# A change to a kernel

A Trainium2 kernel in raw Bass. Each change is traced through the code before it is run; then its result is given, and at the end why.

## The kernel

This version passes the check below. Parts that the changes do not touch are left out, as marked.

~~~python
from contextlib import ExitStack
import concourse.bass as bass
from concourse import mybir
from concourse.alu_op_type import AluOpType as ALU
F32 = mybir.dt.float32
BF16 = mybir.dt.bfloat16
F16 = mybir.dt.float16
I32 = mybir.dt.int32
F32R = mybir.dt.float32r
ACT = mybir.ActivationFunctionType
AX = mybir.AxisListType
P = 128
# ... lines 13 to 15 left out
def build(nc, x, ctx_in, Wq, bq, Wk, bk, Wv, bv, Wo, bo, Wg, Wu, Wd, out):
    B, LQ, D = x.shape
    _, LK, DC = ctx_in.shape
    E, _, F = Wg.shape
    H = 16
    DH = D // H
    SCALE = float(DH) ** -0.5
    T = LQ // P
    NT = B * T
    R = 4
    J = H // R
    PAIRS = H // 2
    VC = 2 * DH + 2
    CB = 512 // LQ
    NC = B // CB
# ... lines 31 to 35 left out
    with ExitStack() as es:
# ... lines 37 to 44 left out
        wv_sb = sb("wv_sb", [DC + 1, D])
        wo_sb = sb("wo_sb", [P, D])
# ... lines 47 to 54 left out
        ident = sb("ident", [P, P])
        k_mask = sb("k_mask", [P, J])
        ones3 = sb("ones3", [3, P])
        half_c = sb("half_c", [P, 4])
        silu_c = sb("silu_c", [P, 4])
        bqs = sb("bqs", [P, 1])
        stats = sb("stats", [P, NT, 6])
        mv = sb("mv", [P, NT, 2])
        rstd = sb("rstd", [P, NT])
        vare = sb("vare", [P, NT])
        xn = sb("xn", [P, 8, D])
        xnT = [sb(f"xnT{i}", [P, CH]) for i in range(2)]
        xbo = x_sb
        x1 = x_sb
        xh = sb("xh", [P, NC, CH], F16)
        xl = sb("xl", [P, NC, CH], F16)
        ctxT = sb("ctxT", [DC + 1, B, 2, LK])
        q_hi = sb("q_hi", [P, B - CB, LQ], F32R)
        q_lo = sb("q_lo", [P, B - CB, LQ], F32R)
        q_all = w16[:, :, :, :].rearrange("p m e f -> p (m e f)").bitcast(F32R)[:, 0:R * (B - CB) * LQ].rearrange(
            "p (r b q) -> p r b q", r=R, b=B - CB)
        k_rows = sb("k_rows", [P, R, B, LK], F32R)
        v_res = sb("v_res", [P, B, PAIRS, DH])
        v_part = [sb(f"v_part{n}", [P, B, PAIRS, VC], BF16) for n in range(3)]
        q_op = sb("q_op", [P, 2, R, LQ], F32R)
        k_op = [sb(f"k_op{i}", [P, R, J * LK], F32R) for i in range(2)]
        nmax = [sb(f"nmax{i}", [P, 2, T, J]) for i in range(2)]
        nmax_parts = [sb(f"nmax_parts{i}", [P, 2, T, 32]) for i in range(2)]
        prob = [sb(f"prob{i}", [P, 4, LQ]) for i in range(2)]
        p_hi = [sb(f"p_hi{i}", [P, 4, LQ], F16) for i in range(2)]
        p_lo = [sb(f"p_lo{i}", [P, 4, LQ], F16) for i in range(2)]
        rsum = sb("rsum", [P, T, PAIRS, 2])
        o_sb = sb("o_sb", [P, T, H, DH])
        oT = sb("oT", [P, LQ])
        wmaxe = sb("wmaxe", [P, 3, E])
# ... lines 90 to 96 left out
        hh = [p_hi[i // 2][:, 2 * (i % 2):2 * (i % 2) + 2, :].rearrange("p r q -> p (r q)") for i in range(4)]
        hl = [p_lo[i // 2][:, 2 * (i % 2):2 * (i % 2) + 2, :].rearrange("p r q -> p (r q)") for i in range(4)]
        yT = v_res[:, :, :, :].rearrange("p b r d -> p (b r d)")
# ... lines 100 to 106 stand in the diff
        U = 2 * B
        s_x = [sem(f"x_loaded{c}") for c in range(NC)]
        s_bo, s_rep = sem("bo_loaded"), sem("weight_columns_repeated")
        s_wsc = sem("weights_scaled")
        s_wme = sem("expert_weight_max")
        s_qall = [sem(f"query_rows_loaded{c}") for c in range(1, NC)]
        s_ctx, s_wq, s_small = sem("ctx_loaded"), sem("wq_loaded"), sem("small_loaded")
        s_w = [sem(f"ffn_weights_loaded{n}") for n in range(E // 2)]
        s_ident, s_cst, s_pset, s_vset, s_mask = (sem("identity_set"), sem("constants_set"), sem("operands_cleared"), sem("ones_set"),
                                                  sem("mask_set"))
        s_bq_ps, s_bqr, s_wv, s_wo = sem("bq_in_psum"), sem("bq_loaded"), sem("wv_loaded"), sem("wo_loaded")
        s_ctxT_ps, s_ctxT, s_kT_ps, s_v_ps = sem("ctxT_in_psum"), sem("ctxT_copied"), sem("kT_in_psum"), sem("v_in_psum")
        s_kh, s_kl = sem("k_hi_ready"), sem("k_lo_ready")
# ... lines 120 to 124 left out
        s_qop = [[sem(f"q_operand_loaded{i}_{h}") for h in range(2)] for i in range(2)]
# ... lines 126 to 128 left out
        s_st_ps, s_p, s_ph, s_pl = sem("shifted_in_psum"), sem("prob_ready"), sem("prob_hi"), sem("prob_lo")
        s_o_ps, s_rs, s_o = sem("out_in_psum"), sem("sums_inverted"), sem("out_normed")
        s_oT_ps, s_oT, s_wo_ps, s_x1 = sem("oT_in_psum"), sem("oT_copied"), sem("wo_in_psum"), sem("x1_ready")
        s_wmax, s_wmT_ps, s_wm1, s_wd = sem("weight_max"), sem("weight_maxT_in_psum"), sem("weight_max_all"), sem("weight_max_diag")
        s_wb_ps, s_fac = sem("weight_max_in_psum"), sem("factors")
        s_wh, s_wl = sem("weights_hi"), sem("weights_lo")
        s_st2, s_mv2, s_ve2, s_rstd2, s_xn2 = sem("ln2_stats"), sem("ln2_mean_var"), sem("ln2_var_eps"), sem("ln2_rstd"), sem("ln2_rows")
# ... lines 136 to 147 left out
        def _(sp):
# ... lines 149 to 197 left out
            for c in range(2, NC):
                sp.wait_ge(s_qall[c - 1], 16 * 2 * R)
            with sp.Fori(2, B // 2) as n:
                chunk_operands(n * 2)
            for c in range(NC):
                sp.wait_ge(s_y, c + 1)
                sp.dma_start(out_view[:, CB * c:CB * c + CB],
                             y_sb[c % 2].rearrange("p (b t d) -> p b t d", b=CB, t=T)).then_inc(s_out[c % 2], 16)
            for i in range(2):
                sp.wait_ge(s_out[i], 16 * NC // 2)
        @block.gpsimd
        def _(pool):
            pool.memset(ident[:, :], 0.0).then_inc(s_cst, 1)
# ... lines 211 to 213 left out
            pool.memset(half_c[:, :], -0.5).then_inc(s_cst, 1)
# ... lines 215 to 220 left out
            def root(c):
                pool.wait_ge(s_ve, c + 1)
                pool.tensor_tensor(rstd[:, 4 * c:4 * c + 4], vare[:, 4 * c:4 * c + 4], half_c[:, :], ALU.pow).then_inc(s_rstd, 1)
            def add_bo(c):
                pool.wait_ge(s_xn, 4 * c + 4)
                pool.tensor_tensor(xbo[:, 4 * c:4 * c + 4, :], x_sb[:, 4 * c:4 * c + 4, :],
                                   bo_sb[:, :].unsqueeze(1).to_broadcast([P, 4, D]), ALU.add).then_inc(s_xbo, 1)
            for c in range(NC):
                root(c)
            pool.wait_ge(s_bo, 16)
            for c in range(NC):
                add_bo(c)
            def prob_low(u, h, reuse):
                pool.wait_ge(s_ph, u + 1)
                if reuse:
                    pool.wait_ge(s_o_ps, u - 1)
                pool.tensor_tensor(p_lo[h][:, :, :], prob[h][:, :, :], p_hi[h][:, :, :], ALU.subtract).then_inc(s_pl, 1)
            def key_operand(u, b, i, h):
                pool.wait_ge(s_st_ps, u - 3)
                pool.tensor_tensor(k_op[i][:, 2 * h:2 * h + 2, :].rearrange("p r (j k) -> p r j k", j=J),
                                   k_rows[:, 2 * h:2 * h + 2, bass.ds(b, 1), :].bitcast(F32).to_broadcast([P, 2, J, LK]),
                                   k_mask[:, :].unsqueeze(1).unsqueeze(3).to_broadcast([P, 2, J, LK]), ALU.mult).then_inc(s_kop, 1)
            for u in range(4):
                prob_low(u, u % 2, u >= 2)
# ... lines 245 to 252 stand in the diff
                pool.tensor_tensor(rstd[:, 4 * c:4 * c + 4], vare[:, 4 * c:4 * c + 4], half_c[:, :], ALU.pow).then_inc(s_rstd2, 1)
            def weights_low(e):
                for m in range(3):
                    pool.wait_ge(s_wh, e * 3 + (m + 1))
                    pool.tensor_tensor(w16[:, 3 + m, bass.ds(e, 1), :], w32[:, m, bass.ds(e, 1), :], w16[:, m, bass.ds(e, 1), :],
                                       ALU.subtract).then_inc(s_wl, 1)
# ... lines 259 to 270 stand in the diff
            nc.scalar.activation(silu_c[:, :], half_c[:, :], ACT.Exp).then_inc(s_table, 1)
            act.wait_ge(s_ctxT_ps, 1)
            for m in range(2):
                nc.scalar.copy(ctxT[0:DC, :, m, :], ps[0:DC, 7, :].rearrange("p (b k) -> p b k", k=LK)).then_inc(s_ctxT, 1)
            act.wait_ge(s_wq, 16)
            nc.scalar.mul(w_op[:, :, :, :], wq_sb[:, :].rearrange("p (r a d) -> p r a d", r=R, a=1).to_broadcast([P, R, 3, 32]), SCALE).then_inc(s_bqs, 1)
            def key_high(r):
# ... lines 278 to 280 left out
                nc.scalar.copy(k_rows[0:3 * 32, r, :, :], ps[0:3 * 32, r, :].rearrange("p (b k) -> p b k", k=LK)).then_inc(s_kh, 1)
            def rows_T(c):
                act.wait_ge(s_xnT_ps, c + 1)
                nc.scalar.copy(xnT[c % 2][:, :], ps[:, XT_BANK[c], :]).then_inc(s_xnT, 1)
            def query_high(c):
                act.wait_ge(s_q_ps, R + c)
                nc.scalar.activation(q_hi[:, CB * (c - 1):CB * c, :], ps[:, Q_BANK[R + c - 1], :].rearrange("p (b q) -> p b q", q=LQ),
                                     ACT.Identity, bias=bqs[:, 0:1]).then_inc(s_qh, 1)
            def first_query_high(r):
                act.wait_ge(s_q_ps, r + 1)
                nc.scalar.activation(q_op[0:3 * 32, :, r, :], ps[0:3 * 32, Q_BANK[r], :].rearrange("p (b q) -> p b q", q=LQ),
# ... lines 292 to 294 left out
            nc.scalar.mul(bq_op[0:3 * 32, :], ps[0:3 * 32, 4, 0:R], SCALE).then_inc(s_bqs, 1)
            key_high(1)
            rows_T(0)
            nc.scalar.mul(bqs[:, :], bq_sb[:, :], SCALE).then_inc(s_bqs, 1)
            act.wait_ge(s_bqs, 2)
            nc.scalar.mul(wq_sb[:, :], wq_sb[:, :], SCALE).then_inc(s_bqs, 1)
            key_high(2)
            key_high(3)
            act.wait_ge(s_bqs, 4)
            for r in range(R):
                first_query_high(r)
            rows_T(1)
            act.wait_ge(s_v_ps, 1)
            act.wait_ge(s_pset, 4)
            for n in range(2):
                for j in range(2):
                    half = slice(LK * j, LK * j + LK)
                    nc.scalar.copy(v_part[0][half, 4 * n:4 * n + 4, :, DH * j:DH * j + DH].rearrange("p b r d -> p (b r) d"),
                                   ps[half, 2 + n, :].rearrange("p (r j d) -> p r j d", j=2, d=DH)[:, :, j, :]).then_inc(s_v1, 1)
            query_high(1)
            rows_T(2)
            query_high(2)
            act.wait_ge(s_vr, 4)
            for j in range(2):
                half = slice(LK * j, LK * j + LK)
                nc.scalar.copy(v_part[1][half, :, :, DH * j:DH * j + DH].rearrange("p b r d -> p (b r) d"),
                               v_res[half, :, :, :].rearrange("p b r d -> p (b r) d")).then_inc(s_v2, 1)
            def shift_rows(u, i, h):
                act.wait_ge(s_nmT_ps, u + 1)
                nc.scalar.copy(q_op[3 * 32:P, i, 2 * h:2 * h + 2, :],
                               ps[0:32, 2 * h, :].rearrange("p (r q) -> p r q", r=2)).then_inc(s_nmT, 1)
            shift_rows(0, 0, 0)
            rows_T(3)
            query_high(3)
            def exps(u, h, reuse):
                act.wait_ge(s_st_ps, u + 1)
                if reuse:
                    act.wait_ge(s_pl, u - 1)
                nc.scalar.activation(prob[h][:, :, :], ps[:, ST_BANK:ST_BANK + 2, :].rearrange("p r (t q) -> p (r t) q", t=2),
                                     ACT.Exp).then_inc(s_p, 1)
            def high_part(u, h, reuse):
                act.wait_ge(s_p, u + 1)
# ... lines 337 to 352 stand in the diff
            for u in range(4):
                slot(u, u // 2, u, u)
# ... lines 355 to 375 stand in the diff
            def high(i, u):
                act.wait_ge(s_h, i + 1)
                nc.scalar.copy(hh[u], h32[u]).then_inc(s_hh, 1)
            def body(e, fresh, split=False):
                for u in range(FT):
                    i = e * FT + u
# ... lines 382 to 387 stand in the diff
                        high(i - 1, (u - 1) % 4)
# ... lines 389 to 404 stand in the diff
        @block.vector
        def _(dve):
            nc.vector.memset(ctxT[DC:DC + 1, :, :, :], 1.0).then_inc(s_vset, 1)
            nc.vector.memset(ones3[:, :], 1.0).then_inc(s_vset, 1)
            dve.wait_ge(s_ident, 1)
            nc.vector.tensor_copy(ident_op[:, :, :, :], ident[:, :].rearrange("p (r a d) -> p r a d", r=R, a=1).to_broadcast([P, R, 3, 32])).then_inc(s_rep, 1)
            nc.vector.tensor_reduce(k_mask[0:3 * 32, :], ident[0:3 * 32, :].rearrange("p (a j d) -> p j a d", j=J, d=DH), AX.XY, ALU.add).then_inc(s_mask, 1)
            nc.vector.tensor_reduce(k_mask[3 * 32:P, :], ident[3 * 32:P, :].rearrange("p (n c) -> p c n", c=J), AX.X, ALU.add).then_inc(s_mask, 1)
            def norm_stats(c):
# ... lines 414 to 416 left out
                for t in range(4 * c, 4 * c + 4):
                    dve.wait_ge(s_st, t + 1)
                    nc.vector.bn_aggr(mv[:, t, :], stats[:, t, :]).then_inc(s_mv, 1)
                dve.wait_ge(s_mv, 4 * c + 4)
                nc.vector.tensor_scalar(vare[:, 4 * c:4 * c + 4], mv[:, 4 * c:4 * c + 4, 1], EPS, None, ALU.add).then_inc(s_ve, 1)
            def norm_rows(c):
# ... lines 423 to 425 left out
                for t in range(4 * c, 4 * c + 4):
                    nc.vector.tensor_scalar(xn[:, t % 8, :], x_sb[:, t, :], mv[:, t, 0:1], rstd[:, t:t + 1], ALU.subtract, ALU.mult).then_inc(s_xn, 1)
            def key_low(r):
                dve.wait_ge(s_kh, r + 1)
                nc.vector.tensor_tensor(k_rows[64:96, r, :, :], ps[64:96, r, :].rearrange("p (b k) -> p b k", k=LK),
                                        k_rows[64:96, r, :, :].bitcast(F32), ALU.subtract).then_inc(s_kl, 1)
            def first_query_low(r):
                dve.wait_ge(s_qh, r + 1)
                nc.vector.scalar_tensor_tensor(out=q_op[32:64, :, r, :], in0=ps[32:64, Q_BANK[r], :].rearrange("p (b q) -> p b q", q=LQ),
                                               scalar=bq_op[32:64, r:r + 1], in1=q_op[32:64, :, r, :].bitcast(F32),
                                               op0=ALU.add, op1=ALU.subtract).then_inc(s_ql, 1)
            def query_low(c):
                dve.wait_ge(s_qh, R + c)
                nc.vector.scalar_tensor_tensor(out=q_lo[:, CB * (c - 1):CB * c, :], in0=ps[:, Q_BANK[R + c - 1], :].rearrange("p (b q) -> p b q", q=LQ),
                                               scalar=bqs[:, 0:1], in1=q_hi[:, CB * (c - 1):CB * c, :].bitcast(F32),
                                               op0=ALU.add, op1=ALU.subtract).then_inc(s_ql, 1)
            def key_operand(u, b, i, h, reuse):
                if reuse:
                    dve.wait_ge(s_st_ps, u - 3)
                nc.vector.tensor_tensor(k_op[i][:, 2 * h:2 * h + 2, :].rearrange("p r (j k) -> p r j k", j=J),
                                        k_rows[:, 2 * h:2 * h + 2, bass.ds(b, 1), :].bitcast(F32).to_broadcast([P, 2, J, LK]),
                                        k_mask[:, :].unsqueeze(1).unsqueeze(3).to_broadcast([P, 2, J, LK]), ALU.mult).then_inc(s_kop, 1)
            def value_residue():
                dve.wait_ge(s_v1, 4)
                for n in range(2):
                    for j in range(2):
                        half = slice(LK * j, LK * j + LK)
                        nc.vector.tensor_tensor(v_res[half, 4 * n:4 * n + 4, :, :].rearrange("p b r d -> p (b r) d"),
                                                ps[half, 2 + n, :].rearrange("p (r j d) -> p r j d", j=2, d=DH)[:, :, j, :],
                                                v_part[0][half, 4 * n:4 * n + 4, :, DH * j:DH * j + DH].rearrange("p b r d -> p (b r) d"),
                                                ALU.subtract).then_inc(s_vr, 1)
            def value_last():
                dve.wait_ge(s_v2, 2)
                for j in range(2):
                    half = slice(LK * j, LK * j + LK)
                    nc.vector.tensor_tensor(v_part[2][half, :, :, DH * j:DH * j + DH].rearrange("p b r d -> p (b r) d"),
                                            v_res[half, :, :, :].rearrange("p b r d -> p (b r) d"),
                                            v_part[1][half, :, :, DH * j:DH * j + DH].rearrange("p b r d -> p (b r) d"),
                                            ALU.subtract).then_inc(s_v3, 1)
            def row_max(u, h):
                dve.wait_ge(s_s_ps, u + 1)
                nc.vector.tensor_reduce(nmax[h][:, :, :, :], ps[:, 2 * h:2 * h + 2, :].rearrange("p r (t j k) -> p (r t j) k", t=T, j=J),
                                        AX.X, ALU.max, negate=True).then_inc(s_nm, 1)
                dve.wait_ge(s_nm, u + 1)
                hi, lo = nmax_parts[h][:, :, :, 0:J], nmax_parts[h][:, :, :, J:2 * J]
# ... lines 471 to 488 stand in the diff
            def weights_low0():
                for m in range(3):
                    dve.wait_ge(s_wh, m + 1)
                    nc.vector.tensor_tensor(w16[:, 3 + m, 0, :], w32[:, m, 0, :], w16[:, m, 0, :], ALU.subtract).then_inc(s_wl, 1)
            def norm2(c):
                dve.wait_ge(s_x1, CB * (c + 1))
                for t in range(4):
                    nc.vector.bn_stats(stats[:, t, :], x1[:, c * 4 + t, :]).then_inc(s_st2, 1)
                dve.wait_ge(s_st2, c * 4 + 4)
                for t in range(4):
                    nc.vector.bn_aggr(mv[:, t, :], stats[:, t, :]).then_inc(s_mv2, 1)
                dve.wait_ge(s_mv2, c * 4 + 4)
                nc.vector.tensor_scalar(vare[:, 4 * c:4 * c + 4], mv[:, 0:4, 1], EPS, None, ALU.add).then_inc(s_ve2, 1)
                if c > 0:
                    dve.wait_ge(s_x2_ps, c)
            def norm2_rows(c):
                dve.wait_ge(s_rstd2, c + 1)
                for t in range(4):
                    nc.vector.tensor_scalar(xn[:, t, :], x1[:, c * 4 + t, :], mv[:, t, 0:1], rstd[:, c * 4 + t:c * 4 + t + 1],
                                            ALU.subtract, ALU.mult).then_inc(s_xn2, 1)
            def rows_low(c):
                dve.wait_ge(s_xh, c + 1)
                nc.vector.scalar_tensor_tensor(out=xl[:, c, :], in0=ps[:, X2_BANK[c], :], scalar=X_SCALE,
                                               in1=xh[:, c, :], op0=ALU.mult, op1=ALU.subtract).then_inc(s_xl, 1)
            def weights_max(e):
# ... lines 514 to 527 stand in the diff
            dve.wait_ge(s_pset, 4)
            for j in range(2):
                nc.vector.memset(v_part[0][LK * j:LK * j + LK, :, :, 2 * DH + j], 1.0).then_inc(s_vset, 1)
# ... lines 531 to 539 left out
            dve.wait_ge(s_kl, R)
            key_operand(0, 0, 0, 0, False)
# ... lines 542 to 544 left out
            key_operand(1, 0, 0, 1, False)
# ... lines 546 to 549 left out
            row_max(0, 0)
# ... lines 551 to 553 left out
            row_max(1, 1)
            query_low(2)
            value_last()
# ... lines 557 to 581 stand in the diff
            dve.wait_ge(s_wm1, 1)
            nc.vector.tensor_scalar(wmaxd[:, 0:3], ident[0:3, 0:3], wmaxd[:, 3:4], None, ALU.mult).then_inc(s_wd, 1)
            dve.wait_ge(s_wb_ps, 1)
            nc.vector.tensor_scalar(wmax[:, :], ps[:, 0, LQ:LQ + 3], 1e-30, 1e30, ALU.max, ALU.min).then_inc(s_wm1, 1)
            dve.wait_ge(s_wm1, 2)
            nc.vector.tensor_scalar(wexp[:, :].bitcast(I32), wmax[:, :].bitcast(I32), 0x7F800000, None, ALU.bitwise_and).then_inc(s_wm1, 1)
            dve.wait_ge(s_wm1, 3)
            nc.vector.reciprocal(fac[:, 4:7], wexp[:, :]).then_inc(s_wm1, 1)
            dve.wait_ge(s_wm1, 4)
            nc.vector.tensor_scalar(wscale[:, :], fac[:, 4:7], W_TOP, None, ALU.mult).then_inc(s_wm1, 1)
            nc.vector.tensor_scalar(fac[:, 0:1], wexp[:, 0:1], 1.0 / (W_TOP * X_SCALE), None, ALU.mult).then_inc(s_wm1, 1)
            nc.vector.tensor_scalar(fac[:, 1:2], fac[:, 4:5], 0.5 / (W_TOP * X_SCALE), None, ALU.mult).then_inc(s_wm1, 1)
            nc.vector.tensor_scalar(fac[:, 3:4], wexp[:, 0:1], wexp[:, 1:2], 2.0 / W_TOP, ALU.mult, ALU.mult).then_inc(s_wm1, 1)
# ... lines 595 to 607 stand in the diff
                nc.vector.scalar_tensor_tensor(out=h32[u], in0=ps[:, 2 + u % 2, :], scalar=fac[:, 1:2],
                                               in1=sg[u], op0=ALU.mult, op1=ALU.mult).then_inc(s_h, 1)
            def low(i, u):
                dve.wait_ge(s_hh, i + 1)
                nc.vector.tensor_tensor(hl[u], h32[u], hh[u], ALU.subtract).then_inc(s_hl, 1)
            def y_out(c):
                dve.wait_ge(s_d, (c + 1) * (E * FT))
                if c > 0:
                    dve.wait_ge(s_y_ps, c)
                nc.vector.tensor_scalar(yT, ps[:, 4, :], fac[:, 2:3], None, ALU.mult).then_inc(s_yT, 1)
            def y_add(c):
# ... lines 619 to 621 left out
                nc.vector.tensor_tensor(y_sb[c % 2].rearrange("p (t d) -> p t d", d=D), ps[:, 6, :].rearrange("p (t d) -> p t d", d=D),
                                        x1[:, 4 * c:4 * c + 4, :], ALU.add).then_inc(s_y, 1)
            def body(e, fresh=False, c=None, split=False):
                for u in range(FT):
# ... lines 626 to 654 stand in the diff
            y_add(NC - 1)
        @block.tensor
        def _(pe):
            pe.wait_ge(s_ident, 1)
            def warm(count):
                for _ in range(count):
                    nc.tensor.transpose(ps[:, 5, 0:P], ident[:, :], ident[:, :])
            warm(12)
            pe.wait_ge(s_ctx, 16)
            for n in range(KT_TILES):
                mm = nc.tensor.transpose(ps[0:DC, 7, P * n:P * n + P], ctx_sb[:, n, :], ident[:, :])
            mm.then_inc(s_ctxT_ps, 1)
            warm(7)
            def bias_rows():
                pe.wait_ge(s_bqr, 16)
                for r in range(R):
                    mm = nc.tensor.matmul(ps[0:3 * 32, 4, r:r + 1], ident_op[:, r, :, :].rearrange("p a d -> p (a d)"), bq_sb[:, :], start=True, stop=True)
                mm.then_inc(s_bq_ps, 1)
            def keys(r):
                nc.tensor.matmul(ps[0:3 * 32, r, :], wk_op[:, r, :, :].rearrange("p a d -> p (a d)"), ctxT[:, :, 0, :], start=True, stop=True).then_inc(s_kT_ps, 1)
            def rows_T(c):
                pe.wait_ge(s_xn, 4 * c + 4)
                for t in range(4):
                    mm = nc.tensor.transpose(ps[:, XT_BANK[c], P * t:P * t + P], xn[:, (4 * c + t) % 8, :], ident[:, :])
                mm.then_inc(s_xnT_ps, 1)
            def first_queries(r):
                nc.tensor.matmul(ps[0:3 * 32, Q_BANK[r], :], w_op[:, r, :, :].rearrange("p a d -> p (a d)"), xnT[0][:, :], start=True, stop=True).then_inc(s_q_ps, 1)
            def queries(c):
                pe.wait_ge(s_xnT, c + 1)
                nc.tensor.matmul(ps[:, Q_BANK[R + c - 1], :], wq_sb[:, :], xnT[c % 2][:, :], start=True, stop=True).then_inc(s_q_ps, 1)
            def scores(u, i, h, reuse):
                pe.wait_ge(s_kop, u + 1)
                if reuse:
                    pe.wait_ge(s_nmT, u - 1)
                for t in range(T):
                    for r in range(2):
                        mm = nc.tensor.matmul(ps[:, 2 * h + r, J * LK * t:J * LK * (t + 1)], q_op[0:3 * 32, i, 2 * h + r, P * t:P * t + P],
                                              k_op[i][0:3 * 32, 2 * h + r, :], start=True, stop=True)
                mm.then_inc(s_s_ps, 1)
            def maxima_T(u, h):
                pe.wait_ge(s_nml, u + 1)
                for r in range(2):
                    for t in range(T):
                        mm = nc.tensor.transpose(ps[0:32, 2 * h, LQ * r + P * t:LQ * r + P * t + P], nmax_parts[h][:, r, t, :], ident[:, :])
                mm.then_inc(s_nmT_ps, 1)
            def shifted(u, i, h, reuse):
                pe.wait_ge(s_nmT, u + 1)
                if reuse:
                    pe.wait_ge(s_p, u)
                for r in range(2):
                    for t in range(2):
# ... lines 706 to 734 stand in the diff
                for t in range(4):
# ... lines 736 to 756 stand in the diff
            keys(0)
            bias_rows()
            keys(1)
            rows_T(0)
            keys(2)
            keys(3)
            pe.wait_ge(s_xnT, 1)
            pe.wait_ge(s_bqs, 2)
            for r in range(R):
                first_queries(r)
            pe.wait_ge(s_ql, 1)
            rows_T(1)
            pe.wait_ge(s_ql, 2)
            pe.wait_ge(s_bqs, 4)
            queries(1)
            scores(0, 0, 0, False)
            pe.wait_ge(s_kl, R)
            pe.wait_ge(s_wv, 32)
            for b in range(B):
                mm = nc.tensor.matmul(ps[:, 2 + b // 4, P * (b % 4):P * (b % 4) + P], ctxT[:, b, :, :].rearrange("p m k -> p (m k)"),
                                      wv_sb[:, :], start=True, stop=True)
            mm.then_inc(s_v_ps, 1)
            pe.wait_ge(s_ql, R)
            rows_T(2)
            queries(2)
            pe.wait_ge(s_vr, 4)
            scores(1, 0, 1, False)
            maxima_T(0, 0)
            rows_T(3)
            pe.wait_ge(s_ql, R + 1)
            queries(3)
# ... lines 788 to 793 stand in the diff
                slot(u, u // 2, u, u, 0)
            with pe.Fori(1, U // 4 - 1) as n:
                for v in range(4):
                    slot(n * 4 + v, n * 2 + v // 2, v, 4 + v, n)
            slot(U - 4, B - 2, 0, U - 4, U // 4 - 1)
            slot(U - 3, B - 2, 1, U - 3, U // 4 - 1)
# ... lines 800 to 811 stand in the diff
                nc.tensor.matmul(dst, ws_hi, hi, start=start, stop=False)
                nc.tensor.matmul(dst, ws_hi, lo, start=False, stop=False)
                return nc.tensor.matmul(dst, ws_lo, hi, start=False, stop=stop)
            def gate_up(i, c, e, u, fresh, arriving):
                if arriving:
                    pe.wait_ge(s_wl, e * 3 + 1)
                if not fresh:
# ... lines 819 to 821 left out
                if arriving:
                    pe.wait_ge(s_wl, e * 3 + 2)
                if not fresh:
# ... lines 825 to 829 left out
            def body(c, e, first=False, arriving=False):
                fresh = c == 0 and first
# ... lines 832 to 837 stand in the diff
                    else:
                        if first and u == 2 and c > 0:
                            pe.wait_ge(s_yT, c)
                        if arriving and u == 2:
                            pe.wait_ge(s_wl, e * 3 + 3)
                        down(i - 2, e, u - 2, first and u == 2, False)
            def rows_back(c):
# ... lines 845 to 847 left out
                for t in range(4):
                    mm = nc.tensor.transpose(ps[:, 6, P * t:P * t + P], yT[:, P * t:P * t + P], ident[:, :])
                mm.then_inc(s_y_ps, 1)
            pe.wait_ge(s_xl, 1)
            for c in range(NC):
                if c > 0:
# ... lines 854 to 866 stand in the diff
            down(last - 1, E - 1, 3, False, True)
            rows_back(NC - 1)
# ... lines 869 to 884 left out
~~~

## The check

Each version is built for the chip and then run in the instruction-level simulator with its race detector on. The run must end, and the outputs must be finite and agree with the reference within bounds. A version can fail by a data race, a semaphore race, a deadlock, NaN or inf, wrong values, a read of memory that it has not written, or a refusal by the build. The simulator fills memory that was never written with NaN and refuses most reads of bytes that still belong to an earlier tile.

## Change 1, to the kernel above

~~~diff
--- before.py
+++ after.py
@@ -100,7 +100,8 @@
         y_sb = [sb("y_sb", [P, CH])[:, :], xn[:, 4:8, :].rearrange("p t d -> p (t d)")]
         ps = es.enter_context(nc.psum_tensor("ps", [P, 8, 512], F32))
         s_table = sem("table_loaded")
-        ST_BANK, O_BANK, OT_BANK = 4, 6, 7
+        E_MID = E // 2
+        ST_BANK, O_BANK = 4, 6
         XT_BANK = (6, 4, 6, 4)
         Q_BANK = (4, 5, 7, 6, 5, 7, 5)
         X2_BANK = (1, 5, 5, 5)
@@ -245,8 +246,8 @@
             pool.wait_ge(s_kop, 8)
             with pool.Fori(1, U // 4 - 1) as n:
                 for v in range(4):
+                    key_operand(n * 4 + (v + 4), n * 2 + (v // 2 + 2), v // 2, v % 2)
                     prob_low(n * 4 + v, v % 2, True)
-                    key_operand(n * 4 + (v + 4), n * 2 + (v // 2 + 2), v // 2, v % 2)
             prob_low(U - 4, 0, True)
             def root2(c):
                 pool.wait_ge(s_ve2, c + 1)
@@ -259,12 +260,20 @@
             root2(0)
             for u in range(U - 3, U):
                 prob_low(u, u % 2, True)
-            weights_low(1)
+            def rows2(c):
+                pool.wait_ge(s_rstd2, c + 1)
+                for t in range(4):
+                    pool.tensor_scalar(xn[:, t, :], x1[:, c * 4 + t, :], mv[:, t, 0:1], rstd[:, c * 4 + t:c * 4 + t + 1],
+                                       ALU.subtract, ALU.mult).then_inc(s_xn2, 1)
+            with pool.Fori(1, E_MID + 1) as e:
+                weights_low(e)
             root2(1)
-            with pool.Fori(2, E) as e:
+            rows2(1)
+            with pool.Fori(E_MID + 1, E) as e:
                 weights_low(e)
             for c in range(2, NC):
                 root2(c)
+                rows2(c)
         @block.scalar
         def _(act):
             act.wait_ge(s_cst, 2)
@@ -337,16 +346,16 @@
                 if reuse:
                     act.wait_ge(s_o_ps, u - 1)
                 nc.scalar.copy(p_hi[h][:, :, :], prob[h][:, :, :]).then_inc(s_ph, 1)
-            def out_T(b):
+            def out_T(b, i):
                 act.wait_ge(s_oT_ps, b + 1)
-                nc.scalar.copy(oT[:, :], ps[:, OT_BANK, 0:LQ]).then_inc(s_oT, 1)
+                nc.scalar.copy(oT[:, :], ps[:, O_BANK + i, 0:LQ]).then_inc(s_oT, 1)
             def slot(u, b, v, at):
                 exps(u, v % 2, at >= 2)
                 if at + 1 < U:
                     shift_rows(u + 1, (v + 1) // 2 % 2, (v + 1) % 2)
+                high_part(u, v % 2, at >= 2)
                 if v % 2 == 0 and at >= 4:
-                    out_T(b - 2)
-                high_part(u, v % 2, at >= 2)
+                    out_T(b - 2, v // 2)
             def rows_high(c):
                 act.wait_ge(s_x2_ps, c + 1)
                 nc.scalar.activation(xh[:, c, :], ps[:, X2_BANK[c], :], ACT.Copy, scale=X_SCALE).then_inc(s_xh, 1)
@@ -355,21 +364,22 @@
             with act.Fori(1, U // 4 - 1) as n:
                 for v in range(4):
                     slot(n * 4 + v, n * 2 + v // 2, v, 4 + v)
-            slot(U - 4, B - 2, 0, U - 4)
-            slot(U - 3, B - 2, 1, U - 3)
-            slot(U - 2, B - 1, 2, U - 2)
-            rows_high(0)
-            slot(U - 1, B - 1, 3, U - 1)
-            act.wait_ge(s_table, 1)
-            nc.scalar.activation(silu_c[:, :], half_c[:, :], ACT.Silu).then_inc(s_table, 1)
-            out_T(B - 2)
             def weights(e):
                 for m in range(3):
                     weight_high(m, e)
             def weight_high(m, e):
                 act.wait_ge(s_wsc, e * 3 + (m + 1))
                 nc.scalar.copy(w16[:, m, bass.ds(e, 1), :], w32[:, m, bass.ds(e, 1), :]).then_inc(s_wh, 1)
+            slot(U - 4, B - 2, 0, U - 4)
+            slot(U - 3, B - 2, 1, U - 3)
+            slot(U - 2, B - 1, 2, U - 2)
+            rows_high(0)
+            exps(U - 1, 1, True)
+            act.wait_ge(s_fac, 1)
             weights(0)
+            high_part(U - 1, 1, True)
+            act.wait_ge(s_table, 1)
+            nc.scalar.activation(silu_c[:, :], half_c[:, :], ACT.Silu).then_inc(s_table, 1)
             def silu(i, u):
                 act.wait_ge(s_g, i + 1)
                 nc.scalar.activation(sg[u], ps[:, u % 2, :], ACT.Silu, scale=fac[:, 0:1]).then_inc(s_sg, 1)
@@ -382,6 +392,10 @@
                     if not fresh:
                         act.wait_ge(s_h, i - 3)
                     silu(i, u)
+                    if fresh and u == 0:
+                        out_T(B - 2, 0)
+                    if fresh and u == 3:
+                        act.wait_ge(s_o_ps, U)
                     if not (fresh and u == 0):
                         if not fresh:
                             act.wait_ge(s_d, i - 4)
@@ -389,16 +403,19 @@
                     if split and u < 3:
                         weight_high(u, e + 1)
             body(0, True, True)
-            out_T(B - 1)
+            out_T(B - 1, 1)
+            with act.Fori(1, E_MID + 1) as e:
+                body(e, False, True)
             rows_high(1)
-            with act.Fori(1, E - 1) as e:
+            with act.Fori(E_MID + 1, E - 1) as e:
                 body(e, False, True)
             body(E - 1, False)
             for c in range(1, NC):
-                body(E * c, False)
+                with act.Fori(E * c, E * c + E_MID + 1) as e:
+                    body(e, False)
                 if c + 1 < NC:
                     rows_high(c + 1)
-                with act.Fori(E * c + 1, E * c + E) as e:
+                with act.Fori(E * c + E_MID + 1, E * c + E) as e:
                     body(e, False)
             act.wait_ge(s_d, NC * E * FT - 4)
             high(NC * E * FT - 1, 3)
@@ -471,18 +488,18 @@
                 nc.vector.tensor_copy(hi.bitcast(F32R), nmax[h][:, :, :, :]).then_inc(s_nmh, 1)
                 dve.wait_ge(s_nmh, u + 1)
                 nc.vector.tensor_tensor(lo, nmax[h][:, :, :, :], hi, ALU.subtract).then_inc(s_nml, 1)
-            def norm_out(b):
+            def norm_out(b, i):
                 dve.wait_ge(s_o_ps, b * 2 + 2)
-                o_ps = ps[:, O_BANK, 0:T * PAIRS * VC].rearrange("p (t r c) -> p t r c", t=T, c=VC)
+                o_ps = ps[:, O_BANK + i, 0:T * PAIRS * VC].rearrange("p (t r c) -> p t r c", t=T, c=VC)
                 nc.vector.reciprocal(rsum[:, :, :, :], o_ps[:, :, :, 2 * DH:VC]).then_inc(s_rs, 1)
                 dve.wait_ge(s_rs, b + 1)
                 for t in range(T):
                     nc.vector.tensor_tensor(o_sb[:, t, :, :].rearrange("p (r j) d -> p r j d", j=2),
                                             o_ps[:, t, :, 0:2 * DH].rearrange("p r (j d) -> p r j d", j=2),
                                             rsum[:, t, :, :].unsqueeze(3).to_broadcast([P, PAIRS, 2, DH]), ALU.mult).then_inc(s_o, 1)
-            def residual(b):
+            def residual(b, i):
                 dve.wait_ge(s_wo_ps, b + 1)
-                nc.vector.tensor_tensor(x1[:, bass.ds(b * T, T), :], ps[:, OT_BANK, LQ:2 * LQ].rearrange("p (t d) -> p t d", t=T),
+                nc.vector.tensor_tensor(x1[:, bass.ds(b * T, T), :], ps[:, O_BANK + i, LQ:2 * LQ].rearrange("p (t d) -> p t d", t=T),
                                         xbo[:, bass.ds(b * T, T), :], ALU.add).then_inc(s_x1, 1)
             def weight_scale(m, e):
                 nc.vector.tensor_scalar(w32[:, m, bass.ds(e, 1), :], w32[:, m, bass.ds(e, 1), :], wscale[:, m:m + 1], None, ALU.mult).then_inc(s_wsc, 1)
@@ -514,14 +531,14 @@
                 nc.vector.tensor_reduce(wmaxe[:, :, bass.ds(e, 1)], w32[:, :, bass.ds(e, 1), :], AX.X, ALU.max,
                                         apply_absolute_value=True).then_inc(s_wme, 1)
             def slot(u, b, v, at):
-                if v % 2 == 1 and at >= 5:
-                    residual(b - 2)
                 if v % 2 == 1 and at >= 3:
-                    norm_out(b - 1)
-                if at + 2 < U:
-                    row_max(u + 2, v % 2)
+                    norm_out(b - 1, 1 - v // 2)
                 if at < 4:
                     key_operand(u + 4, b + 2, v // 2, v % 2, True)
+                if at + 3 < U:
+                    row_max(u + 3, 1 - v % 2)
+                if v % 2 == 0 and at >= 4:
+                    residual(b - 2, v // 2)
             norm_stats(0)
             dve.wait_ge(s_small, 32)
             nc.vector.tensor_copy(wk_op[:, :, :, :], wk_sb[:, :].rearrange("p (r a d) -> p r a d", r=R, a=1).to_broadcast([DC + 1, R, 3, 32])).then_inc(s_rep, 1)
@@ -557,25 +574,25 @@
             query_low(3)
             key_operand(2, 1, 1, 0, False)
             key_operand(3, 1, 1, 1, False)
+            row_max(2, 0)
             for n in range(E // 2):
                 dve.wait_ge(s_w[n], 48)
             for u in range(4):
                 slot(u, u // 2, u, u)
-                if u % 2 == 1:
-                    weights_max(u // 2)
+                if u > 0:
+                    weights_max(u - 1)
             dve.wait_ge(s_xbo, NC)
             with dve.Fori(1, U // 4 - 1) as n:
                 for v in range(4):
                     slot(n * 4 + v, n * 2 + v // 2, v, 4 + v)
                     if v % 2 == 0:
-                        weights_max(n * 2 + v // 2)
+                        weights_max(n * 2 + (v // 2 + 1))
             slot(U - 4, B - 2, 0, U - 4)
-            norm2(0)
-            weights_max(E - 2)
+            weights_max(E - 1)
             slot(U - 3, B - 2, 1, U - 3)
-            weights_max(E - 1)
             dve.wait_ge(s_wme, E)
             nc.vector.tensor_reduce(wmax[:, :], wmaxe[:, :, :], AX.X, ALU.max).then_inc(s_wmax, 1)
+            norm2(0)
             norm2_rows(0)
             dve.wait_ge(s_wmT_ps, 1)
             nc.vector.tensor_reduce(wmaxd[:, 3:4], ps[0:3, 0, 0:P], AX.X, ALU.max).then_inc(s_wm1, 1)
@@ -595,13 +612,12 @@
             dve.wait_ge(s_wm1, 8)
             nc.vector.tensor_scalar(fac[:, 2:3], fac[:, 3:4], wexp[:, 2:3], None, ALU.mult).then_inc(s_fac, 1)
             dve.wait_ge(s_fac, 1)
-            for m in range(3):
-                weight_scale(m, 0)
+            weight_scale(0, 0)
             slot(U - 1, B - 1, 3, U - 1)
+            weight_scale(1, 0)
+            weight_scale(2, 0)
             rows_low(0)
             weights_low0()
-            residual(B - 2)
-            norm_out(B - 1)
             def hidden(i, u):
                 dve.wait_ge(s_u, i + 1)
                 dve.wait_ge(s_sg, i + 1)
@@ -626,29 +642,42 @@
                     i = e * FT + u
                     if split and u < 3:
                         weight_scale(u, e + 1)
+                    if fresh and u == 2:
+                        dve.wait_ge(s_pl, U)
                     hidden(i, u)
                     if not (fresh and u == 0):
+                        if fresh and u == 3:
+                            dve.wait_ge(s_o_ps, U)
                         low(i - 1, (u - 1) % 4)
                     if c is not None:
                         if u == 1 and c > 0:
                             y_out(c - 1)
-                        if u == 1 and c + 1 < NC:
-                            norm2(c + 1)
-                        if u == 2 and c + 1 < NC:
-                            norm2_rows(c + 1)
+                        if fresh and u == 2:
+                            residual(B - 2, 0)
+                            norm_out(B - 1, 1)
                 if c is not None:
                     if c > 0:
                         y_add(c - 1)
-                    if c + 1 < NC:
-                        rows_low(c + 1)
             body(0, True, 0, True)
-            residual(B - 1)
-            with dve.Fori(1, E - 1) as e:
+            residual(B - 1, 1)
+            with dve.Fori(1, E_MID) as e:
+                body(e, split=True)
+            norm2(1)
+            body(E_MID, split=True)
+            rows_low(1)
+            with dve.Fori(E_MID + 1, E - 1) as e:
                 body(e, split=True)
             body(E - 1)
             for c in range(1, NC):
                 body(E * c, False, c)
-                with dve.Fori(E * c + 1, E * c + E) as e:
+                with dve.Fori(E * c + 1, E * c + E_MID) as e:
+                    body(e)
+                if c + 1 < NC:
+                    norm2(c + 1)
+                body(E * c + E_MID)
+                if c + 1 < NC:
+                    rows_low(c + 1)
+                with dve.Fori(E * c + E_MID + 1, E * c + E) as e:
                     body(e)
             low(NC * E * FT - 1, 3)
             y_out(NC - 1)
@@ -706,29 +735,29 @@
                         mm = nc.tensor.matmul(ps[:, ST_BANK + r, LQ * t:LQ * t + LQ], k_op[i][:, 2 * h + r, P * t:P * t + P],
                                               q_op[:, i, 2 * h + r, :], start=True, stop=True)
                 mm.then_inc(s_st_ps, 1)
-            def values(u, b, h, reuse):
+            def values(u, b, i, h, reuse):
                 pe.wait_ge(s_ph, u + 1)
                 pe.wait_ge(s_pl, u + 1)
                 if reuse and h == 0:
-                    pe.wait_ge(s_o, b * T)
+                    pe.wait_ge(s_x1, b - 1)
                 for t in range(T):
                     for r in range(4):
                         c0 = (t * PAIRS + 4 * h + r) * VC
                         terms = [(p_hi, 0), (p_hi, 1), (p_hi, 2), (p_lo, 0), (p_lo, 1), (p_lo, 2)]
                         for k, (part, n) in enumerate(terms):
-                            mm = nc.tensor.matmul(ps[:, O_BANK, c0:c0 + VC], part[h][:, r, P * t:P * t + P],
+                            mm = nc.tensor.matmul(ps[:, O_BANK + i, c0:c0 + VC], part[h][:, r, P * t:P * t + P],
                                                   v_part[n][:, bass.ds(b, 1), 4 * h + r, :].rearrange("p a c -> p (a c)"),
                                                   start=(k == 0), stop=(k == len(terms) - 1))
                 mm.then_inc(s_o_ps, 1)
-            def out_T(b):
+            def out_T(b, i):
                 pe.wait_ge(s_o, b * T + T)
                 for t in range(T):
-                    mm = nc.tensor.transpose(ps[:, OT_BANK, P * t:P * t + P], o_sb[:, t, :, :].rearrange("p h d -> p (h d)"), ident[:, :])
+                    mm = nc.tensor.transpose(ps[:, O_BANK + i, P * t:P * t + P], o_sb[:, t, :, :].rearrange("p h d -> p (h d)"), ident[:, :])
                 mm.then_inc(s_oT_ps, 1)
-            def project(b):
+            def project(b, i):
                 pe.wait_ge(s_oT, b + 1)
                 for t in range(T):
-                    mm = nc.tensor.matmul(ps[:, OT_BANK, LQ + D * t:LQ + D * t + D], oT[:, P * t:P * t + P], wo_sb[:, :], start=True, stop=True)
+                    mm = nc.tensor.matmul(ps[:, O_BANK + i, LQ + D * t:LQ + D * t + D], oT[:, P * t:P * t + P], wo_sb[:, :], start=True, stop=True)
                 mm.then_inc(s_wo_ps, 1)
             def rows2_T(c):
                 pe.wait_ge(s_xn2, c * 4 + 4)
@@ -736,21 +765,21 @@
                     mm = nc.tensor.transpose(ps[:, X2_BANK[c], P * t:P * t + P], xn[:, t, :], ident[:, :])
                 mm.then_inc(s_x2_ps, 1)
             def slot(u, b, v, at, n):
-                i, h = v // 2, v % 2
-                if at + 2 < U:
-                    if at >= 2:
-                        pe.wait_ge(s_qop[1 - i][h], n * 32 + 32 * i)
-                    scores(u + 2, 1 - i, h, True)
+                h = v % 2
                 if at + 1 < U:
                     shifted(u + 1, (v + 1) // 2 % 2, (v + 1) % 2, True)
-                if h == 0 and at >= 4:
-                    project(b - 2)
-                if at >= 1:
-                    values(u - 1, b - 1 + h, 1 - h, h == 1 and at >= 3)
                 if at + 2 < U:
                     maxima_T(u + 2, h)
-                if h == 1 and at >= 3:
-                    out_T(b - 1)
+                if at + 3 < U:
+                    if at >= 1:
+                        pe.wait_ge(s_qop[(v + 3) // 2 % 2][1 - h], n * 32 + 32 * ((v + 3) // 4))
+                    scores(u + 3, (v + 3) // 2 % 2, 1 - h, True)
+                if h == 0 and at >= 4:
+                    project(b - 2, v // 2)
+                if at >= 1:
+                    values(u - 1, b - 1 + h, (v - 1) // 2 % 2, 1 - h, at >= 5)
+                if h == 1 and 3 <= at < U - 1:
+                    out_T(b - 1, 1 - v // 2)
             pe.wait_ge(s_ctxT, 2)
             pe.wait_ge(s_vset, 1)
             pe.wait_ge(s_rep, 2)
@@ -788,6 +817,7 @@
             pe.wait_ge(s_ql, R + NC - 1)
             shifted(0, 0, 0, False)
             maxima_T(1, 1)
+            scores(2, 1, 0, True)
             pe.wait_ge(s_v3, 2)
             pe.wait_ge(s_wo, 16)
             for u in range(4):
@@ -800,12 +830,10 @@
             pe.wait_ge(s_wmax, 1)
             nc.tensor.transpose(ps[0:3, 0, 0:P], wmax[:, :], ident[:, :]).then_inc(s_wmT_ps, 1)
             rows2_T(0)
-            slot(U - 2, B - 1, 2, U - 2, U // 4 - 1)
             pe.wait_ge(s_wd, 1)
             nc.tensor.matmul(ps[:, 0, LQ:LQ + 3], ones3[0:3, :], wmaxd[0:3, 0:3], start=True, stop=True).then_inc(s_wb_ps, 1)
+            slot(U - 2, B - 1, 2, U - 2, U // 4 - 1)
             slot(U - 1, B - 1, 3, U - 1, U // 4 - 1)
-            project(B - 2)
-            values(U - 1, B - 1, 1, False)
             def three(dst, m, e, cols, hi, lo, start, stop):
                 ws_hi = w16[:, m, bass.ds(e, 1), cols].rearrange("p a c -> p (a c)")
                 ws_lo = w16[:, 3 + m, bass.ds(e, 1), cols].rearrange("p a c -> p (a c)")
@@ -832,6 +860,11 @@
                 for u in range(FT):
                     i = (c * E + e) * FT + u
                     gate_up(i, c, e, u, fresh and u < 2, arriving and u == 0)
+                    if fresh and u == 0:
+                        out_T(B - 2, 0)
+                    if fresh and u == 1:
+                        project(B - 2, 0)
+                        values(U - 1, B - 1, 1, 1, False)
                     if u < 2:
                         if not fresh:
                             down(i - 2, (E - 1) if first else e - 1, u + 2, False, first and u == 1)
@@ -854,13 +887,15 @@
                     pe.wait_ge(s_xl, c + 1)
                 body(c, 0, first=True, arriving=(c == 0))
                 if c == 0:
-                    out_T(B - 1)
-                    project(B - 1)
+                    out_T(B - 1, 1)
+                    project(B - 1, 1)
                 if c > 0:
                     rows_back(c - 1)
+                with pe.Fori(1, E_MID + 1) as e:
+                    body(c, e, arriving=(c == 0))
                 if c + 1 < NC:
                     rows2_T(c + 1)
-                with pe.Fori(1, E) as e:
+                with pe.Fori(E_MID + 1, E) as e:
                     body(c, e, arriving=(c == 0))
             last = NC * E * FT
             down(last - 2, E - 1, 2, False, False)
~~~

### Trace

1. Hunks in order.
 - Constants: E_MID added. OT_BANK (7) removed, so O_BANK + i gives banks 6 and 7.
 - Pool: the key_operand/prob_low order is swapped in the loop. rows2(c) is new on Pool for c = 1 to 3. weights_low is split at E_MID.
 - Act: out_T moves after high_part and reads bank 6+i. weights(0) moves before high_part(U-1). out_T(B-2) moves into body 0. The rows_high positions move.
 - DVE: norm_out, residual and row_max(u+3) are reordered. weights_max is shifted. norm2 and rows_low are placed at E_MID, and norm2_rows(c>0) is gone from DVE.
 - PE: values waits on s_x1. scores(u+3) follows shifted and maxima_T. The tail is reordered.

2. Sizes. NC = B/CB, and the four-entry XT_BANK gives NC = 4. V tiling by b//4 over two banks gives B = 8, so CB = 2, LQ = 256, T = 2, U = 16, U//4 = 4. E is not printed. E//2 weight loads and the old schedule (weights_max once per 2 slots) suggest E = 8: old calls were 0,1 in the first slots, then n*2+v//2 for n = 1,2 giving 2..5, then E-2, E-1 = 6,7. So E = 8 and E_MID = 4.

3. weights_max coverage. First slots u = 1,2,3 give 0,1,2. The loop n = 1,2 gives 2n+1, 2n+2 = 3,4,5,6. The tail gives 7. That makes eight increments, so s_wme reaches E.

4. Bank use per batch. In PE slot u, values(u-1, b-1+h, (v-1)//2%2, ...). For v=0: u-1 is odd, batch b-1, i = (-1)//2%2 = 1; batch b-1 is odd for v=0 (b even). For v=1: batch b, i=0. v=2: batch b-1 (even), i=0. v=3: batch b, i=1. So the bank is 6 + batch%2. DVE norm_out(b-1, 1-v//2): v=1, b even, batch odd, i=1; v=3 gives i=0. residual(b-2, v//2) matches. PE project(b-2, v//2) and out_T(b-1, 1-v//2) match as well.

5. Does values(batch b) overwrite live data in bank 6+b%2? Its previous user is batch b-2, whose last reader is residual(b-2), the (b-1)th s_x1. The line `pe.wait_ge(s_x1, b - 1)` with h == 0 and at>=5 covers batch 2 onwards: at = 5 is values(4), batch 2, wait 1. The s_x1 increment comes from residual in DVE slot at=4 for batch 0. In the bank, out_T writes columns 0:256 after s_o, when norm_out has read o_ps; T*PAIRS*VC = 2*8*18 = 288 words (DH = 8, VC = 18), so columns 256:288 overlap with project's LQ range. Project follows out_T through s_oT, so s_o is complete. Act reads columns 0:256 while project waits on s_oT. That serialises.

6. Bank 6/7 prior uses: XT_BANK 6, Q_BANK 6 and 7, ctxT in 7. values(0) occurs in slot 1 on bank 6. Q_BANK[3]=6 is read by first_query; s_ql R waited. rows_T(2) uses bank 6, read by Act before query_high. Bank 7 is Q_BANK[5], c=2, read by query_low(2); `pe.wait_ge(s_ql, R + NC - 1)` covers it. Q_BANK[6]=5 is c=3, also covered before shifted(0).

7. Score lookahead. scores(u+3) writes banks 2h', 2h'+1 with h' = 1-h. Its banks were last held by scores(u+1), then transposed maxima (u+1) in bank 2h'. Row_max(u+1) reads finished before maxima_T(u+1), which waits s_nml. shift_rows(u+1) on Act reads bank 2h'; scores(u+3) waits s_nmT >= u+2, which is exactly u+1 shifted rows done. Good. Also s_kop >= u+4. Reading q_op rows 0:96 of slot (u+3)//2%2: the wait on s_qop.

8. Wait values. For u+3 with at >= 1: slot 1 handles unit 4, batch 2, i = (1+3)//2%2 = 0, half 1-1 = 0, value n*32+32*((4)//4) = 32 with n=0. v=2: unit 5, i=0, half 1, 32. v=3: unit 6, i=1, half 0, 32. Next n=1, v=0: unit 7, i=1, half 1, 32+0 = 32. Old: unit 4 at slot 2 (n=0, v=2, i=1): s_qop[0][0] wait 0+32. Unit 6 at slot 4 (n=1, v=0, i=0): s_qop[1][0], 32. These agree.

9. Is the load of q_op for unit 4 able to proceed? The sync engine's chunk_operands body is left out; it must wait on readers of q_op[0], presumably s_st_ps. q_op[0] half 0 is read by scores(0) and shifted(0). Shifted(0) runs before slot 0, shifted(1) in slot 0, shifted(2) in slot 1 before scores(4). So half 0 and 1 are free by slot 0's end. The load of half 1 (unit 5) needs shifted(1), done in slot 0. Batch 3 half 0 (unit 6) needs shifted(2), in slot 1; half 1 needs shifted(3), in slot 2. scores(6) runs in slot 3 and scores(7) in slot 4, so even a wait for both halves would be met by program order.

10. Does shift_rows(u+2) for q_op rows 96:128 collide? Its slot parity and s_nmT_ps order are unchanged: shift_rows(4) follows maxima_T(4), which follows row_max(4) and scores(4), after shifted(2). Reader shifted(0) is done.

11. k_op. Key operand u+4 waits s_st_ps >= u+1, shifted(u) done. DVE makes units 0 to 7: key_operand(u+4) in slots 0..3 before row_max(u+3). scores(u+3) in slot u needs s_kop >= u+4. PE slot 1 needs s_kop 5, made in DVE slot 0 after st_ps >= 1. DVE slot 0 then does row_max(3), which needs scores(3) in PE slot 0 with s_kop 4. No cycle. Pool in loop: unit n*4+v+4 = 8 waits s_st_ps 5 (shifted(4), PE slot 3). scores(8) is in PE slot 5. Pool's prior prob_low(0..3) needs s_ph 4: exps(3) after shifted(3), PE slot 2; high_part(3) needs s_o_ps >= 2, values(1) in PE slot 2. Closed.

12. Act/PE loop in steady state. Act slot 4: exps(4), shift_rows(5) needing maxima_T(5) in PE slot 3, high_part(4) needing s_o_ps 3 (values(2), slot 3), out_T(0) needing PE out_T(0) in slot 3 with s_o 2 (DVE slot 3, needing s_o_ps 2). PE slot 4: shifted(5) needs s_nmT 6 and s_p 5; maxima_T(6) needs row_max(6) in DVE slot 3; scores(7); project(0) needs Act's out_T(0); values(3). DVE slot 4: row_max(7), residual(0). PE slot 5: shifted(6) needs shift_rows(6), Act slot 5, after Act out_T(0), done. values(4) needs s_x1 1, from DVE slot 4 after row_max(7). DVE slot 5: norm_out(1) needs s_o_ps 4 (slot 4). No cycle.

13. nmax buffers. row_max(u+3) overwrites nmax[h'], last read on DVE inside row_max(u+1), and nmax_parts[h'], last read by maxima_T(u+1). row_max waits s_s_ps u+4; scores(u+3) waits s_nmT >= u+2, after maxima_T(u+1). Ordered.

14. Tail. The DVE lines between s_fac and slot(U-1) include slot(U-2), apparently in omitted lines 595 on. Scores end at slot U-4 (unit 15). PE slot U-3 (13): shifted(14), maxima_T(15), values(12). Then wmax transposes into bank 0 columns 0:128. Bank 0 last holds maxima_T(14), read by shift_rows(14) on Act; PE's shifted(14) waited s_nmT 15. Bank 0 free. PE needs s_wmax after slot 13. Fine.

15. rows2_T(0) uses bank 1; scores(14) in bank 1 was read by row_max(14), ordered. norm2(0) needs s_x1 2: residual(1) at DVE slot 6. Pool root2(0) follows prob_low(12), which needs s_ph 13; reachable.

16. The matmul into bank 0 LQ:LQ+3 now precedes PE slot 14 and needs s_wd, from DVE after s_wmT_ps. norm2_rows(0) on DVE precedes that and needs root2(0) on Pool. prob_low(12) needs Act high_part(12), needing s_o_ps 11. All earlier. DVE reads wmax, then fac, in the omitted or later lines; slot(14) on DVE is only residual(5), needing project(5) in PE slot 14, which needs Act out_T(5).

17. Act: exps(15), wait s_fac 1, weights(0) waiting s_wsc 1..3. DVE: weight_scale(0,0), slot(15): norm_out(6), needing s_o_ps 14 (values(13), PE slot 14); then weight_scale 1, 2. Act high_part(15) needs s_o_ps 14. values(13) needs high_part(13), earlier. exps(15) needs shifted(15), PE slot 14. PE slot 15 is values(14), needing p_lo(14). No wait on weights. Closed.

18. Body 0. PE gate_up(0) needs s_xl and weights_low0; then out_T(6) needs s_o 14, done in slot 15. At u=1: gate_up(1), project(6) needs Act out_T(6), which follows silu(0). values(15) needs s_pl 16 and s_ph 16; bank 7 h=1, no x1 wait. DVE hidden(2) is preceded by s_pl 16; h32/hh alias p buffers: hh[2], hh[3] and hl[2], hl[3] sit in p_hi[1], p_lo[1], read by values(15).

19. Can high(2) write hh[2] before values(15)? Act waits s_o_ps U at u==3 before high(2): closed. DVE low(2) at u=3 waits s_o_ps U too. hh[0], hh[1] are p_hi[0], read by values(14): Act high(0) waits s_h 1, after PE gate_up(0), issued after values(14); matmuls complete in order. h32's aliasing is in omitted lines, presumably prob; hidden(2)'s s_pl U suits it.

20. Bank 4 and 5: down accumulates in bank 4, which held shifted(15)'s ST_BANK; exps(15) precedes silu. X2_BANK[1] = 5, ST_BANK+1: likewise.

21. norm2(1) on DVE writes mv[:, 0:4] and stats. mv is read by rows2(c) on Pool now. norm2(2) rewrites mv[:,0:4] after the wait in norm2(1)? Its `if c > 0: dve.wait_ge(s_x2_ps, c)` sits at the end, after the mv writes. For norm2(1): the mv reader norm2_rows(0) on DVE is covered by rows_low(0)'s wait for s_xh 1, which comes after rows2_T(0). For norm2(2): readers are Pool rows2(1). DVE has run rows_low(1) beforehand, which waits s_xh 2, from Act rows_high(1) after s_x2_ps 2, from rows2_T(1) after s_xn2 8. So Pool finished reading mv. Closed by `dve.wait_ge(s_xh, c + 1)`.

22. xn[:, 0:4] written by Pool rows2(1) while PE rows2_T(0) may read? norm2(1) waits s_x2_ps 1 only after its s_ve2 increment. Pool root2(1) waits s_ve2 2, then rows2(1) waits s_rstd2 2, its own. Nothing in that chain formally comes after the trailing wait. But norm2(1) runs after body(0), whose hidden waits s_u from PE gate_up, issued after rows2_T(0); DVE rows_low(0) also waits s_xh 1, hence s_x2_ps 1. So s_ve2 2 comes after. For c=2: rows2_T(1) preceded rows_low(1). Closed.

23. s_ve2 and mv waits: norm2(1) waits s_x1 4, early. x1 read by rows2(c) on Pool: norm2 has waited s_x1 for those rows, and Pool's s_ve2 chain follows. For c=3, residual(7) by DVE itself, waited in norm2(3).

24. Pool operand legality: tensor_scalar on SBUF with [P,1] pointers, fp32; no PSUM. rstd written by Pool, waited on s_rstd2. xn[:, 4:8] is y_sb[1], distinct.

25. Deadlock at rows: PE, body(c,4) then rows2_T(c+1) needs s_xn2, from Pool after weights_low(1..4) and root2(1). DVE norm2(1) comes after body(3), then body(4), then rows_low(1), which needs rows_high(1) on Act after body(4), needing rows2_T(1) after PE body(0,4). DVE body(4) scales weights for e=5 and hidden needs PE gate_up of expert 4. Pool weights_low(4) needs s_wh 15, from Act body(3) split. Act body(4) high lags by one. PE body(4) needs down up to its i-2, not the last hidden. Down lag: down(i-2) needs hl(i-2), available. No cycle. rows2_T(1) to bank 5: no other users until rows_high.

26. Chunks c>0: DVE body(8c) has y_out; s_yT wait exists on PE. X2_BANK 5 rewritten by rows2_T(2): prior readers rows_low(1), rows_high(1), waited by s_xl 2 in PE. xh/xl are per chunk. y_add reads bank 6, used by rows_back(0): last use residual(6) on bank 6, done in DVE body 0. PE's rows_back wait is left out, but s_yT there follows residual by DVE order.

27. Forecast. The riskiest new accesses are Pool's rows2 on mv and xn, ordered by DVE's s_xh wait in rows_low. The second is two-bank attention, ordered by the s_x1 wait. No fault shows in the printed lines; omitted chunk_operands waits and the h32 aliasing leave some doubt. A pass is expected.

Verdict before the run: it passes the check (chance of passing: 77 in 100).

### Result

The version deadlocked.

~~~text
DeadlockException: Deadlock detected!
simulate(): machine quiescent with 50 timeline(s) still parked — deadlock:
  core 0 I-1586: parked on SemWait { wait: SyncWait { sync_type: semaphore, id: 189, ant_name: Some("up_in_psum"), wait_mode: sem_ge_imm, wait_value: Some(1), wait_reg: None }, receive_overhead_ns: 11 }
  core 0 I-186: parked on SemWait { wait: SyncWait { sync_type: semaphore, id: 197, ant_name: Some("y_ready"), wait_mode: sem_ge_imm, wait_value: Some(1), wait_reg: None }, receive_overhead_ns: 0 }
  core 0 I-3230: parked on SemWait { wait: SyncWait { sync_type: semaphore, id: 171, ant_name: Some("x1_ready"), wait_mode: sem_ge_imm, wait_value: Some(6), wait_reg: None }, receive_overhead_ns: 29 }
~~~

## Trying a fix

Three of the 50 parked timelines are shown. "x1_ready" >= 6 is `pe.wait_ge(s_x1, b - 1)` with b = 7, reached by `values(14, 7, ...)` in the tensor engine's `slot(U - 1, ...)`. The vector engine waits for "up_in_psum" 1 in `hidden(0)`, and sync for "y_ready" 1; both stand behind it. `residual` moved from odd slots to even ones, so `residual(0)` to `residual(4)` run in slots 4 to 12 and give 5. `residual(5)` belongs to slot 14, but the vector tail calls only `slot` for `U - 4`, `U - 3` and `U - 1`. Before, slot 14 was empty there and slot 15 made that residual. The moved condition `if v % 2 == 0 and at >= 4:` sets off the fault. The repair must supply `residual(5, 1)` before any vector wait that depends on `values(14)`; the missing slot call, before slot 15, does so.

~~~diff
--- before.py
+++ after.py
@@ -614,4 +614,5 @@
             dve.wait_ge(s_fac, 1)
             weight_scale(0, 0)
+            slot(U - 2, B - 1, 2, U - 2)
             slot(U - 1, B - 1, 3, U - 1)
             weight_scale(1, 0)
~~~

Vector slot 14 does only `residual(5, 1)`. It needs `project(5)`, which precedes `values(14)` and needs the scalar engine's `out_T(5)`, none of them behind vector slot 15, so no cycle forms. `s_x1` reaches 6 there, and 8 after the last two residuals, which `norm2(3)` needs. The read of bank 7 ends before `values(14)` overwrites it. The risk is a second fault in the feed-forward part, which has not run, and in the left-out aliases of `sg` and `h32`. Chance of passing: 80 in 100.

The patched version passed the check.

The run confirms that the missing vector call was the fault and that nothing later blocks; the patched version was not run on a chip. The patch cures the fault and keeps the whole change. The added wait for `project(5)` does not tie vector slot 15 to anything later than before: `norm_out(6)` in that slot already waits for `s_o_ps` 14, which `values(13)` gives, and the tensor engine issues `values(13)` after `project(5)` in its slot 14. By the printed waits, the call could also follow vector `slot(U - 1, ...)`, a placement no run tested.

## Why change 1 failed

The rule comes from the code: a wait for a count is met only if that many increments can come before it without passing through the wait itself. Before the change, `values` waited on `s_o`, not on `s_x1`, and the odd slots carried `residual`, so leaving out an even slot in the vector tail lost nothing. A chip would hang too; the Trainium skill's hang-debugging page lists unsatisfiable semaphore waits as a cause.

The trace in hindsight. Step 14 went wrong: "include slot(U-2), apparently in omitted lines 595 on". Those lines are not omitted; they stand in the diff. The vector tail is printed whole, from `slot(U - 3, ...)` through the `s_wm1` chain to `slot(U - 1, ...)`, and the call is not in it.

Step 16 built on that with "slot(14) on DVE is only residual(5)": it named the very work that no line called, and ended there. Step 5 tested the new `s_x1` wait at batch 2 only, not at the last trip. Step 4's "residual(b-2, v//2) matches" checked the banks, not whether every batch has a call. Step 17's "No wait on weights. Closed." passed over the `s_x1` wait in `values(14)`. Step 27's "No fault shows in the printed lines" is false for the same reason.

To carry over. When work moves between slots of a schedule whose calls are written out by hand, list every call on that engine, the tail included, and count the increments against each wait, the last one included; a slot call left out because it was empty may now have work to do.
